# A change to a kernel

A Trainium2 kernel in Tile. Each change is traced through the code before it is run; then its result is given, and at the end why.

## The inputs

From the reference program:

~~~python
kernel_name = 'mk_decoder_postln_d2_seqx_r4_229e72'
~~~

The reference program's inputs, by name, type and shape:

~~~text
x: float32 [4, 512, 256]
ctx_1024: float32 [4, 1601, 256]
fside_1xSxS2_0: float32 [1, 512, 1601]
mask_BxS2_if1: int32 [4, 1601]
L0_attn_theta_K: float32 [256, 256]
L0_attn_theta_V: float32 [256, 256]
L0_attn_theta_Q: float32 [256, 256]
L0_attn_W0: float32 [256, 256]
L0_attn_b0: float32 [256]
L0_xattn_W1: float32 [256, 256]
L0_xattn_b1: float32 [256]
L0_xattn_W2: float32 [256, 256]
L0_xattn_b2: float32 [256]
L0_ffn_Wr: float32 [256, 8]
L0_ffn_br: float32 [8]
L0_ffn_Wi: float32 [8, 256, 1024]
L0_ffn_bi: float32 [8, 1024]
L0_ffn_Wg: float32 [8, 256, 1024]
L0_ffn_bg: float32 [8, 1024]
L0_ffn_Wo: float32 [8, 1024, 256]
L0_ffn_bo: float32 [8, 256]
L0_ffn_gamma: float32 [8, 256]
L0_ffn_beta: float32 [8, 256]
L1_attn_w_qkv: float32 [768, 256]
L1_attn_w_out: float32 [256, 256]
L1_xattn_Wq: float32 [256, 256]
L1_xattn_bq: float32 [256]
L1_xattn_Wk: float32 [256, 256]
L1_xattn_bk: float32 [256]
L1_xattn_Wv: float32 [256, 256]
L1_xattn_bv: float32 [256]
L1_xattn_Wo: float32 [256, 256]
L1_xattn_bo: float32 [256]
L1_ffn_ln_gamma: float32 [256]
L1_ffn_ln_beta: float32 [256]
L1_ffn_fc1_q: int32 [256, 1024]
L1_ffn_fc1_scales: float32 [2, 1024]
L1_ffn_fc1_bias: float32 [1024]
L1_ffn_fc2_q: int32 [1024, 256]
L1_ffn_fc2_scales: float32 [8, 256]
L1_ffn_fc2_bias: float32 [256]
~~~

## The kernel

This version passes the check below. Parts that the changes do not touch are left out, as marked.

~~~python
import math
from contextlib import ExitStack, contextmanager
import concourse.bass as bass
import concourse.tile as tile
from concourse import mybir
from concourse.masks import make_identity
from concourse._compat import with_exitstack
F32 = mybir.dt.float32
I32 = mybir.dt.int32
BF16 = mybir.dt.bfloat16
AF = mybir.ActivationFunctionType
ALU = mybir.AluOpType
AX = mybir.AxisListType
PSUM = bass.MemoryType.PSUM
P = 128
B, S, D = 4, 512, 256
S2 = 1601
NT = S // P
NKT = (S2 + P - 1) // P
KLAST = S2 - (NKT - 1) * P
E, FF = 8, 1024
NF = FF // P
NH, HD = 16, 16
# ... lines 24 to 29 left out
def kn_of(kt):
    return P if kt < NKT - 1 else KLAST
@with_exitstack
def decoder(ctx: ExitStack, tc: tile.TileContext, a: dict, out: bass.AP):
    nc = tc.nc
    persist = ctx.enter_context(tc.tile_pool(name="persist", bufs=1))
    small = ctx.enter_context(tc.tile_pool(name="small", bufs=4))
    psum = {}
    @contextmanager
    def psum_stage(n, pairs=3):
        with tc.tile_pool(name=f"psA{n}", bufs=pairs, space=PSUM) as pa:
            with tc.tile_pool(name=f"psB{n}", bufs=8 - 2 * pairs, space=PSUM) as pb:
                psum["A"], psum["B"] = pa, pb
                yield
    def wide():
        return psum["A"].tile([P, 2, 512], F32, tag="wide", name="wide")
    def bank():
        return psum["B"].tile([P, 512], F32, tag="bank", name="bank")
# ... lines 48 to 59 left out
    def weight(pool, name):
        src = a[name]
        t = pool.tile([P, 2, src.shape[1]], F32, tag=name, name=name)
        nc.sync.dma_start(t, src.rearrange("(c p) n -> p c n", p=P))
        return t
    def row(pool, name):
        n = a[name].shape[0]
# ... lines 67 to 69 left out
    def column(pool, name):
        src = a[name]
        t = pool.tile([P, src.shape[1]], F32, tag=name, name=name)
# ... lines 73 to 102 left out
    def rstd_newton(mv, n=NT):
        half = small.tile([P, NT], F32, tag="half", name="half")[:, :n]
        nc.vector.tensor_scalar(half, mv[:, :, 1], 1e-5, -0.5, ALU.add, ALU.mult)
        bits = small.tile([P, NT], I32, tag="bits", name="bits")[:, :n]
        nc.vector.tensor_scalar(bits, half.bitcast(I32), 1, None, ALU.logical_shift_right)
        rs = small.tile([P, NT], F32, tag="rstd", name="rstd")[:, :n]
        nc.vector.tensor_scalar(rs.bitcast(I32), bits, -1.0, float(0x9EF759DF), ALU.mult, ALU.add)
        for _ in range(3):
            part = small.tile([P, NT], F32, tag="part", name="part")[:, :n]
            nc.vector.tensor_tensor(part, rs, half, ALU.mult)
# ... lines 113 to 144 left out
    def transposed(src):
        ps = wide()
# ... lines 147 to 160 left out
    p2in = ph2in.enter_context(tc.tile_pool(name="p2in", bufs=1))
# ... lines 162 to 164 left out
    with (
        psum_stage(2, 2),
        tc.tile_pool(name="p1w", bufs=1) as p1w,
        tc.tile_pool(name="p1", bufs=2) as p1,
        ExitStack() as ordered,
    ):
# ... lines 171 to 179 left out
        ps = wide()
# ... lines 181 to 184 left out
        ps = bank()
        mm(ps[:, :D], [(ones, b0)])
        nc.vector.tensor_copy(b0b, ps[:, :D])
        w1 = weight(p2in, "w1")
        w2T = weight(p2in, "w2T")
        b1 = column(p2in, "b1")
        b2 = column(p2in, "b2")
        fs = p2in.tile([P, NT, S2], F32, tag="fs", name="fs")
        nc.sync.dma_start(fs, a["fside"].rearrange("o (t p) k -> p (o t) k", p=P))
        def load_ctxT(pool, b):
            t = pool.tile([P, 2, S2], F32, tag="ctxT", name="ctxT")
            nc.sync.dma_start(t, a["ctxT"][b].rearrange("(c p) k -> p c k", p=P))
            return t
        KHALF = (NKT + 1) // 2
        def load_ctx(b):
            ta = p2in.tile([P, KHALF, D], F32, tag="ctxa", name="ctxa")
            nc.sync.dma_start(ta, a["ctx"][b, : KHALF * P].rearrange("(t p) d -> p t d", p=P))
            tb = p2in.tile([P, NKT - KHALF, D], F32, tag="ctxb", name="ctxb")
            n = (NKT - 1) * P
            nc.sync.dma_start(
                tb[:, : NKT - 1 - KHALF, :],
                a["ctx"][b, KHALF * P : n].rearrange("(t p) d -> p t d", p=P),
            )
            nc.sync.dma_start(tb[:KLAST, NKT - 1 - KHALF, :], a["ctx"][b, n:])
            return [ta[:, k, :] for k in range(KHALF)] + [tb[:, k, :] for k in range(NKT - KHALF)]
        ctx_first = (load_ctxT(p2in, 0), load_ctx(0))
# ... lines 211 to 226 left out
        def ttt(b):
# ... lines 228 to 230 left out
            for n, w in (("kT", thK), ("qT", thQ)):
                ps = wide()
# ... lines 233 to 236 left out
                kq.append(t)
# ... lines 238 to 242 left out
            for i in range(NT):
                blk = slice(i * P, (i + 1) * P)
                n = slice(i * P, S)
                ps = wide()
# ... lines 247 to 256 left out
            for l in range(1, NLEV):
                pt = bank()
# ... lines 259 to 262 left out
                pa = bank()
# ... lines 264 to 270 left out
                pc = bank()
# ... lines 272 to 278 left out
            def out_of(j):
                ps = bank()
# ... lines 281 to 286 left out
            for j in range(NT):
                blk = slice(j * P, (j + 1) * P)
                ps = bank()
# ... lines 290 to 298 left out
                ps = bank()
# ... lines 300 to 304 left out
            yield
            to_xT(b)
        ordered.enter_context(tc.manual_schedule())
        going, waiting, turn = [ttt(0)], [1, 2, 3], 0
        while going:
            for g in list(going):
                if next(g, going) is going:
                    going.remove(g)
            turn += 1
            if waiting and len(going) < 2 and turn >= 7:
                going.append(ttt(waiting.pop(0)))
            if turn == 9:
                clear_rows()
    stage.enter_context(psum_stage(0))
    moe_w = ExitStack()
    pmw = moe_w.enter_context(tc.tile_pool(name="pmw", bufs=2, side="right"))
    prt = moe_w.enter_context(tc.tile_pool(name="prt", bufs=1, side="right"))
    rsm = moe_w.enter_context(tc.tile_pool(name="rsm", bufs=2, side="right"))
# ... lines 323 to 329 stand in the diff
                nc.gpsimd.indirect_dma_start(
                    t, None, a[name], bass.IndirectOffsetOnAxis(ap=e, axis=0)
                )
            ts.append(t)
        return ts
    def unordered(key, inst):
        tc.declare_no_dep(inst.ins, group=key, reason="rows of their own")
        tc.add_to_no_dep_group(key, inst.ins)
    wr = weight(prt, "Wr")
    br = row(prt, "br")
    cmoe = prt.tile([P, a["c_moe"].shape[1]], F32, tag="cmoe", name="cmoe")
    nc.sync.dma_start(cmoe, a["c_moe"])
    before = prt.tile([P, P], F32, tag="before", name="before")
    nc.sync.dma_start(before, a["c_before"])
    full = prt.tile([P, P], F32, tag="full", name="full")
    nc.gpsimd.memset(full, 1.0)
    fields, at_ = {}, 0
    for name, n in (("iota", E), ("base", E), ("more", NMORE), ("upto", E * E), ("dyn", NDYN), ("p", 2)):
# ... lines 348 to 357 left out
    expert_in = ("eWi", "eWg")
# ... lines 359 to 366 left out
    def first_of(p, sel):
        m = t4("tm")
        nc.vector.tensor_reduce(m, p, AX.X, ALU.max)
        at = t48("tat")
        nc.vector.tensor_tensor(at, p, bcE(m), ALU.is_equal)
        where = t48("twh")
        nc.vector.tensor_scalar(where, at, -16.0, None, ALU.mult)
# ... lines 374 to 379 left out
    def route(b):
        ps = bank()
# ... lines 382 to 419 left out
        ps = bank()
# ... lines 421 to 440 left out
        placed.append(rows)
# ... lines 442 to 444 left out
        picks.append(ws)
# ... lines 446 to 455 left out
    def blocks_left():
        ps = bank()
# ... lines 458 to 523 left out
    VW = HD + 1
    VROW = NH * VW + HD - 1
    vd = {b: tc.dram_tile((P, NKT * VROW), F32, name=f"vd{b}") for b in (2, 3)}
    with tc.tile_pool(name="p2", bufs=2) as p2, ExitStack() as ordered:
# ... lines 528 to 530 left out
        side = p2.tile([P, 2], F32, tag="side", name="side", bufs=1)
        ps = wide()
# ... lines 533 to 535 left out
        ps = bank()
# ... lines 537 to 539 left out
        ps = wide()
# ... lines 541 to 543 left out
        ps = bank()
        for c in range(2):
            mm(ps[:, c : c + 1], [(wT[:, o, c * P : (c + 1) * P], b21[:, o : o + 1]) for o in range(2)])
        nc.vector.tensor_copy(side, ps[:, :2])
        QSCALE = 1.0 / math.sqrt(D)
        parts = ((0, 1024), (1024, S2 - 1024))
# ... lines 550 to 552 left out
        def more_columns(b):
            if b < B:
                ctxTs[b] = load_ctxT(p2 if b % 2 else p2in, b)
        def queries(b):
            q = p2.tile([P, 2, S], F32, tag="q", name="q", bufs=1)
            ps = wide()
            for o in range(2):
                mm(ps[:, o, :], [(gram[:, c, o * P : (o + 1) * P], xT[b][:, c, :]) for c in range(2)])
            for o in range(2):
                nc.vector.tensor_scalar(
                    q[:, o, :], ps[:, o, :], side[:, o : o + 1], QSCALE, ALU.add, ALU.mult
                )
            qs[b] = q
        def scored(b, t):
            blk = slice(t * P, (t + 1) * P)
            sc = p2.tile([P, S2], F32, tag="sc", name="sc")
            mx = small.tile([P, 2], F32, tag="mx", name="mx")
            for h, (k0, kw) in enumerate(parts):
                ps = wide()
# ... lines 572 to 578 left out
                nc.vector.tensor_tensor_reduce(
                    out=sc[:, k0 : k0 + kw],
                    in0=flat[:, :kw],
                    in1=fs[:, t, k0 : k0 + kw],
# ... lines 583 to 593 left out
        def turned(b, t):
            sc = scs.pop((b, t))
            pT = p2.tile([P, NKT, P], F32, tag="pT", name="pT")
            for k0 in (0, 8):
                ps = wide()
                flat = ps.rearrange("p a n -> p (a n)")
                for kt in range(k0, min(k0 + 8, NKT)):
# ... lines 601 to 606 left out
                else:
                    n = NKT - 1 - k0
                    nc.vector.tensor_copy(
                        pT[:, k0 : NKT - 1, :], flat[:, : n * P].rearrange("p (k q) -> p k q", q=P)
                    )
                    nc.vector.tensor_copy(pT[:KLAST, NKT - 1, :], flat[:KLAST, n * P : (n + 1) * P])
            pTs[b, t] = pT
        def weighted(b, t):
            pT = pTs.pop((b, t))
            if t == 0:
                rs_[b] = p2.tile([P, NT, D], F32, tag="r", name="r", bufs=1)
            ps = bank()
            mm(ps[:, :D], [(pT[: kn_of(kt), kt, :], ctxns[b][kt][: kn_of(kt)]) for kt in range(NKT)])
            rs = small.tile([P, 1], F32, tag="rs", name="rs")
            nc.vector.reciprocal(rs, sums.pop((b, t)))
# ... lines 622 to 624 left out
        def closing(b):
            r = rs_.pop(b)
            mv = moments(r)
            rs = rstd_ln(mv)
            yield
            for t in range(NT):
                nc.vector.tensor_scalar(
                    x[b][:, t, :], r[:, t, :], mv[:, t, 0:1], rs[:, t : t + 1], ALU.subtract, ALU.mult
                )
            for _ in range(2):
                yield
            to_xT(b)
            for _ in range(2):
                yield
            yield from route(b)
            if b < B - 1:
                scatter(b)
        ordered.enter_context(tc.manual_schedule())
        tc.keep_in_program_order(nc.scalar.preload_act_table_set(EXP_AND_LN))
        more_columns(1)
        queries(0)
# ... lines 646 to 679 stand in the diff
        def tail():
            if tails and next(tails[0], tails) is tails:
                tails.pop(0)
        for i in range(len(steps) + 1):
            if i + 1 < len(steps):
                b, t = steps[i + 1]
                scored(b, t)
                if t == NT - 1:
                    more_columns(b + 2)
                    if b + 1 < B:
                        queries(b + 1)
# ... lines 691 to 696 stand in the diff
                weighted(b, t)
                if t == NT - 1:
                    if b + 1 < B:
# ... lines 700 to 712 stand in the diff
        assert not tails
        wrow, xrow, count = blocks_left()
        for f in values:
            f()
        ordered.close()
        scatter(B - 1, lambda inst: unordered("xs", inst))
    ph2in.close()
    late_w, late_a = ExitStack(), ExitStack()
    plw = late_a.enter_context(tc.tile_pool(name="plw", bufs=1))
    QS = 1.0 / math.sqrt(HD)
    p4a = late_a.enter_context(tc.tile_pool(name="p4a", bufs=1))
    mrow = tc.dram_tile((4 * B, S2), F32, name="mrow")
    live = p4a.tile([P, 4 * B], F32, tag="live", name="live")
    liveb = p4a.tile([P, B, 2], F32, tag="liveb", name="liveb")
    bob = p4a.tile([P, D], F32, tag="bob", name="bob")
    def const(pool, name, shape, queue):
        t = pool.tile(shape, F32, tag=name, name=name)
        queue.dma_start(t, a[name])
        return t
    qd = [tc.dram_tile((NH * 32, S), F32, name=f"qd{b}") for b in range(B)]
    ksd = [tc.dram_tile((NH * 32, S), F32, name=f"ksd{b}") for b in range(B)]
    kcd = [tc.dram_tile((NH * 32, S2), F32, name=f"kcd{b}") for b in range(B)]
    def by_head(t):
        return t.rearrange("(h r) n -> h r n", r=32)
    def behind(t, rows):
        nc.scalar.dma_start(by_head(t)[:, HD:, :], a[rows].rearrange("(h r) n -> h r n", r=HD))
    def group_tiles(pool, name, n):
# ... lines 740 to 750 stand in the diff
        for name in ("qkvQ", "qkvK", "xaQ", "xaK", "qkvV", "xaV", "outP", "xaO"):
            W[name] = weight(plw, name)
        bqc = column(plw, "bq")
        bkc = column(plw, "bk")
        bvc = column(plw, "bv")
        bo_x = row(plw, "xa_bo")
        def halves(kind, m):
            return (m,) if kind == "first" else (2 * m, 2 * m + 1)
        def weights_of(block, name, h):
            kind, m = block
            hs = halves(*block)
            if h < len(hs):
                e = m if kind == "first" else wrow[:, hs[h] : hs[h] + 1]
                loaded.setdefault((block, name), []).extend(
                    load_expert(e, (name,), p3 if name == "eWo" else pmw)
                )
        def rows_of(block):
            kind, m = block
            xb = p3.tile([P, 2, D], F32, tag="xb", name="xb", bufs=3)
            if kind == "first":
# ... lines 771 to 773 left out
            else:
                for h in range(2):
                    at = xrow[:, 2 * m + h : 2 * m + h + 1]
                    nc.gpsimd.indirect_dma_start(
                        xb[:, h, :], None, xs, bass.IndirectOffsetOnAxis(ap=at, axis=0)
                    )
            loaded[block, "x"] = xb
        def turned(block):
            xb = loaded[block, "x"]
            ps = bank()
# ... lines 784 to 791 left out
            loaded[block, "xT"] = xbT
        def first_half(block, nxt):
            xbT = loaded.pop((block, "xT"))
            g = p3.tile([P, NF, BLK], F32, tag="g", name="g")
            for name, func in (("eWi", AF.Gelu), ("eWg", AF.Sigmoid)):
                ws = loaded.pop((block, name))
                for i in range(2):
# ... lines 799 to 804 left out
                    pv = wide().rearrange("p a (h n) -> p (a h) n", n=width)
                    dst = part
                    if func == AF.Sigmoid:
                        dst = p3.tile([P, 4, BLK], F32, tag="sg", name="sg")
                        dst = dst.rearrange("p f (h n) -> p (f h) n", n=width)
                    for k, f in enumerate(fs_):
                        mm(
                            pv[:, k, :],
                            [
                                (w[:, c * FF + f * P : c * FF + (f + 1) * P], xbT[:, c, cols])
                                for c in range(2)
                            ],
                        )
                    for k, f in enumerate(fs_):
                        bias = w[:, 2 * FF + f : 2 * FF + f + 1]
                        nc.scalar.activation(dst[:, k, :], pv[:, k, :], func, bias=bias)
                    if func == AF.Sigmoid:
                        nc.vector.tensor_tensor(part, part, dst, ALU.mult)
# ... lines 823 to 829 stand in the diff
            pv = ps.rearrange("p (h d) -> p h d", d=D)
            r = p3.tile([P, 2, D], F32, tag="rb", name="rb")
            for h in range(2):
                wo = wos[h % len(wos)]
                blk = slice(h * P, (h + 1) * P)
                mm(pv[:, h, :], [(g[:, f, blk], wo[:, f * D : (f + 1) * D]) for f in range(NF)])
                if len(wos) == 1 and h == 0:
                    continue
                hs = slice(0 if len(wos) == 1 else h, h + 1)
                k = hs.stop - hs.start
                nc.vector.tensor_tensor(r[:, hs], pv[:, hs], xb[:, hs], ALU.add)
                bo, gam, bet = (
                    wo[:, None, (NF + q) * D : (NF + q + 1) * D].to_broadcast([P, k, D]) for q in range(3)
                )
                nc.vector.tensor_tensor(r[:, hs], r[:, hs], bo, ALU.add)
                mv = moments(r[:, hs], k)
                rs = rstd_of(mv, eps12, k)
                for q in range(k):
                    nc.vector.tensor_scalar(
                        r[:, hs.start + q, :], r[:, hs.start + q, :], mv[:, q, 0:1], rs[:, q : q + 1],
                        ALU.subtract, ALU.mult,
                    )
                eng = nc.gpsimd if nxt else nc.vector
                eng.tensor_tensor(r[:, hs], r[:, hs], gam, ALU.mult)
                eng.tensor_tensor(r[:, hs], r[:, hs], bet, ALU.add)
                row = m * BLK if kind == "first" else E * BLK + (2 * m + h) * P
# ... lines 856 to 866 stand in the diff
            nc.scalar.dma_start(later, a["c_later"])
            ready["later"] = p4a.tile([P, 2 * P], BF16, tag="later", name="later")
            yield
            nc.gpsimd.tensor_copy(ready["later"], later)
            qt, ks = ready["qt"], ready["ks"] = [group_tiles(p4a, n, S) for n in ("qt", "ks")]
            at = qt + ks
            for i, k0 in enumerate(range(0, S2, 512)):
                kw = min(512, S2 - k0)
                for h in range(2):
                    nc.scalar.dma_start(at[2 * i + h][:, :kw], a["ctxT"][0, h * P : (h + 1) * P, k0 : k0 + kw])
            yield
            for i, k0 in enumerate(range(0, S2, 512)):
                kw = min(512, S2 - k0)
                if i < B - 1:
                    pair = [xT[1 + i][:, h, :] for h in range(2)]
                else:
                    pair = [p4a.tile([P, kw], F32, tag=f"turn{h}", name=f"turn{h}") for h in range(2)]
                for t, name in zip(pair, ("c_cos", "c_sin")):
                    nc.scalar.dma_start(t, a[name][:, k0 : k0 + kw])
                ready["turn", i] = pair
            yield
            for b in range(B):
                behind(qd[b], "c_rowq")
                behind(ksd[b], "c_rowks")
                yield
            for b in range(B):
                behind(kcd[b], "c_rowkc")
                yield
            ngs = ready["ngs"] = []
            for i in range(2 * NT):
                t = p4a.tile([P, 4, 32], F32, tag=f"ng{i}", name=f"ng{i}")
# ... lines 898 to 904 stand in the diff
                kw = min(401, S2 - k0)
                mi = p3.tile([4 * B, 401], I32, tag="mi", name="mi", bufs=1)[:, :kw]
                for b in range(B):
                    nc.sync.dma_start(
                        mi[4 * b : 4 * b + 4, :], a["mask"][b, k0 : k0 + kw].partition_broadcast(4)
                    )
                mf = p3.tile([4 * B, 401], F32, tag="mf", name="mf", bufs=1)[:, :kw]
                nc.vector.tensor_scalar(mf, mi, 0.0, MASKED, ALU.is_equal, ALU.mult)
                nc.sync.dma_start(mrow[:, k0 : k0 + kw], mf)
                nc.vector.tensor_reduce(any_[:, c : c + 1], mf, AX.X, ALU.max)
                yield
            for b in range(B):
                nc.scalar.dma_start(
                    by_head(kcd[b])[:, HD + 4, :], mrow[4 * b].partition_broadcast(NH)
                )
            yield
            left = p3.tile([4 * B, 1], F32, tag="left", name="left", bufs=1)
# ... lines 922 to 928 left out
            ps = bank()
            mm(ps[:, : 4 * B], [(ones16, dia)])
            nc.vector.tensor_copy(live, ps[:, : 4 * B])
            for b in range(B):
                nc.vector.tensor_scalar(liveb[:, b, :], bqc, live[:, 4 * b : 4 * b + 1], None, ALU.mult)
            yield
            ps = bank()
            mm(ps[0:1, :D], [(bvc[:, c : c + 1], W["xaO"][:, c, :]) for c in range(2)])
            nc.vector.tensor_tensor(bo_x, bo_x, ps[0:1, :D], ALU.add)
            yield
            ps = bank()
            mm(ps[:, :D], [(ones, bo_x)])
            nc.vector.tensor_copy(bob, ps[:, :D])
        loaded, ready = {}, {}
        for e in range(2):
            for name, t in zip(expert_in, expert_first[e]):
                loaded[("first", e), name] = [t]
        first_loads = set(loaded)
        def run(blocks, work):
# ... lines 948 to 968 stand in the diff
        def beside():
            ready["total"] = nc.values_load(count[0:1, 0:1], min_val=0, max_val=NDYN)
            yield from attention_first()
        more = beside()
        ordered.enter_context(tc.manual_schedule())
        run(blocks, more)
        for _ in more:
            pass
        ordered.close()
        def rest(m):
            if m < NDYN // 2:
                with tc.If(ready["total"] > 2 * m):
                    with tc.manual_schedule():
                        run([("more", m)], iter(()))
                    rest(m + 1)
        rest(11)
    moe_w.close()
    stage.close()
    with ExitStack() as s4:
        p4c = s4.enter_context(tc.tile_pool(name="p4c", bufs=1))
        p4 = s4.enter_context(tc.tile_pool(name="p4", bufs=2))
        ps2 = s4.enter_context(tc.tile_pool(name="ps2", bufs=3, space=PSUM))
        ps1 = s4.enter_context(tc.tile_pool(name="ps1", bufs=4, space=PSUM))
        psv = s4.enter_context(tc.tile_pool(name="psv", bufs=1, space=PSUM))
        s4.enter_context(tc.manual_schedule())
        LEAD = 4
        chunks = [(k, min(512, S2 - k)) for k in range(0, S2, 512)]
        NBIG = S2 // 512
        TAIL = S2 - NBIG * 512
        alone = []
        def spare():
# ... lines 1000 to 1008 stand in the diff
        def from_rows(tiles, dram, g):
            nc.sync.dma_start(tiles[g], dram[g * P : (g + 1) * P, :])
        units = [(b, g, cross) for cross in (False, True) for b in range(B) for g in range(NG)]
        index = {u: i for i, u in enumerate(units)}
        extras = [[] for _ in range(len(units) + 3)]
        quiet = [[] for _ in range(len(units) + 3)]
        starts = [[] for _ in range(len(units) + 3)]
        state = {}
        def raw_tile():
            return p4.tile([P, S + 1], F32, tag="raw", name="raw", bufs=4)[:, :S]
        def combined(b):
            ws = picks[b]
            def gather(y, t, k):
                i = (2 * b + k) * NT + t
                nc.gpsimd.indirect_dma_start(
                    y, None, ys, bass.IndirectOffsetOnAxis(ap=yrows[:, i : i + 1], axis=0)
                )
# ... lines 1026 to 1058 left out
        def self_rows(b, c):
# ... lines 1060 to 1065 left out
            def rows():
                for g in (2 * c, 2 * c + 1):
                    from_rows(kself, ksd[b], g)
                    from_rows(qt, qd[b], g)
            return [lambda: item("qkvK", ksd[b], 1.0), lambda: item("qkvQ", qd[b], QS)], rows
        def self_values(b):
            def item(k):
                ps = one()[:, :D]
                mm(ps, [(xT[b][:, c, k * P : (k + 1) * P], W["qkvV"][:, c, :]) for c in range(2)])
                dst = vself[b % 2][:, k, : NH * VW].rearrange("p (h r) -> p h r", r=VW)
                nc.scalar.copy(dst[:, :, :HD], ps.rearrange("p (h r) -> p h r", r=HD))
            return [lambda k=k: item(k) for k in range(NT)]
        def rotated(raw, n, ks, eng, tables=None):
            cos, sin = tables or (cosT[:, ks], sinT[:, ks])
            swp = p4.tile([P, S + 1], F32, tag="swp", name="swp")[:, :S]
            nc.vector.stream_shuffle(swp[:, :n], raw[:, :n], [i ^ 1 for i in range(32)])
            eng.tensor_tensor(raw[:, :n], raw[:, :n], cos[:, :n], ALU.mult)
            eng.tensor_tensor(swp[:, :n], swp[:, :n], sin[:, :n], ALU.mult)
            eng.tensor_tensor(raw[:, :n], raw[:, :n], swp[:, :n], ALU.add)
        going = []
        def flush(n):
            while len(going) > n:
                going.pop(0)()
        stream, chunk_tiles = [], []
        def chunk(n):
            while len(chunk_tiles) < min(n + 2, len(stream)):
# ... lines 1092 to 1097 left out
                chunk_tiles.append(t)
            return [chunk_tiles[n][:, h, :] for h in range(2)]
        def context(b, keys, values, here=None):
            def key(src, i, c, eng):
# ... lines 1102 to 1107 left out
                rotated(raw, kw, slice(k0, k0 + kw), eng, ready["turn", i] if here else None)
                going.append(lambda: to_rows(kcd[b], c, k0, kw, raw[:, :kw]))
            def value(src, k):
                kn, c0 = kn_of(k), (k % 4) * P
                ps = one()[:, :D]
                mm(ps[:kn], [(src()[c][:, c0 : c0 + kn], W["xaV"][:, c, :]) for c in range(2)])
                dst = vals[b % 2][:kn, k, : NH * VW].rearrange("p (h r) -> p h r", r=VW)
                nc.scalar.copy(dst[:, :, :HD], ps[:kn].rearrange("p (h r) -> p h r", r=HD))
            items = []
            for i in sorted({*keys, *values}):
                if here is None:
                    src = lambda n=len(stream): chunk(n)
                    stream.append((b, i))
                else:
                    src = lambda i=i: here[2 * i : 2 * i + 2]
                eng = nc.gpsimd if here is None else nc.vector
                if i in keys:
                    items += [lambda s=src, i=i, c=c: key(s, i, c, eng) for c in range(2)]
                if i in values:
                    items += [lambda s=src, k=k: value(s, k) for k in range(4 * i, min(4 * i + 4, NKT))]
            return items
        def cross_queries(b, c):
            def item():
# ... lines 1131 to 1137 left out
                going.append(lambda: to_rows(qd[b], c, 0, S, raw))
            def rows():
                flush(0)
                for g in (2 * c, 2 * c + 1):
                    from_rows(qt, qd[b], g)
# ... lines 1143 to 1145 left out
        def slot1(u, s):
            b, g, cross = u
            heads = (2, 3) if s % 2 == 0 else (0, 1)
# ... lines 1149 to 1152 left out
            kt = (kcross if cross else kself)[g]
            tiles = [
                (j, slice(j * 32, j * 32 + 32), ps1.tile([P, 512], F32, tag="one", name="one"))
                for j in heads
            ]
            if cross and i == 0:
                for t in range(NT):
                    for j, rows, ps in tiles:
                        mm(
                            ps[:, t * TAIL : (t + 1) * TAIL],
                            [(qt[g][rows, t * P : (t + 1) * P], kt[rows, NBIG * 512 :])],
# ... lines 1164 to 1174 left out
            for j, rows, ps in tiles:
                mm(ps, [(qt[g][rows, t * P : (t + 1) * P], kt[rows, c * 512 : (c + 1) * 512])])
            def reduce():
                for j, rows, ps in tiles:
                    if cross:
                        nc.vector.tensor_reduce(pm[:, t, j, c : c + 1], ps, AX.X, ALU.max)
                    else:
                        nc.vector.tensor_tensor_reduce(
                            out=ps,
                            in0=ps,
                            in1=diagq[:, 384 - t * P : 896 - t * P],
# ... lines 1186 to 1191 left out
                if s % 2 == 1 and c == (NBIG - 1 if cross else 0):
                    nc.vector.tensor_reduce(
                        ngs[(index[u] % 2) * NT + t][:, :, HD],
# ... lines 1195 to 1200 left out
        def subtracted(u):
            pt = one()
            for t in range(NT):
                ng = ngs[(index[u] % 2) * NT + t]
# ... lines 1205 to 1208 left out
            nc.vector.tensor_tensor(q2, qt[u[1]], pt, ALU.add)
            state["q2", u] = q2
        def scores(u, k, half, h):
            b, g, cross = u
            kn = kn_of(k) if cross else P
            kt, q2 = (kcross if cross else kself)[g], state["q2", u]
            ps = one() if u == units[-1] and half else spare()
            rows = slice((2 * half + h) * 32, (2 * half + h) * 32 + 32)
# ... lines 1217 to 1220 left out
        def exponents(u, k, half, pair):
            kn = kn_of(k) if u[2] else P
            ex = p4.tile([P, 2, S], F32, tag="ex", name="ex", bufs=4)
            if not u[2]:
                for ps in pair:
                    nc.tensor.matmul(
                        ps[:, k * P : (k + 1) * P], later_[:, :P], later_[:, P:], start=False, stop=True
# ... lines 1228 to 1230 left out
            state["ex", u, k, half] = ex
        def weighted(u, k, q0=0, q1=S):
            b, g, cross = u
            kn = kn_of(k) if cross else P
            n = NKT if cross else NT
            if k == 0 and q0 == 0:
                state["po"] = psv.tile([P, 512], F32, tag="po", name="po")
            for j in range(4):
                ex = state["ex", u, k, j // 2]
                c0 = (4 * g + j) * VW
                nc.tensor.matmul(
                    state["po"][j * 32 : j * 32 + 32, q0:q1],
                    (vals if cross else vself)[b % 2][:kn, k, c0 : c0 + 32],
# ... lines 1244 to 1249 left out
        def finish(u):
# ... lines 1251 to 1253 left out
            if g == 0:
                state["at"] = p4.tile([P, NT, D], F32, tag="at", name="at", bufs=1)
            at = state["at"]
            def divided():
# ... lines 1258 to 1262 left out
                nc.vector.reciprocal(rd, pv[:, :, :, HD])
                nc.vector.tensor_tensor(
                    at[:, :, g * 64 : (g + 1) * 64].rearrange("p t (j r) -> p t j r", r=HD),
                    pv[:, :, :, :HD],
                    rd[:, :, :, None].to_broadcast([P, NT, 4, HD]),
# ... lines 1268 to 1273 left out
            def turned(c):
# ... lines 1275 to 1277 left out
                for t in range(NT):
                    nc.tensor.transpose(
                        pt[:, t * P : (t + 1) * P], at[:, t, c * P : (c + 1) * P], ident
# ... lines 1281 to 1314 left out
        def dequantized(i):
            first, m = i < 4, i % 4
            def load():
                q = p4.tile([P, S + 1], I32, tag="raw", name="raw", bufs=4)[:, :S]
                sc = p4.tile([P, S + 1], F32, tag="swp", name="swp")[:, :S]
                if first:
# ... lines 1321 to 1332 left out
            def multiply():
                if first:
                    f1[m] = p4a.tile([P, S + 1], F32, tag=f"ks{m}", name=f"f1{m}")[:, :S]
                    dst = f1[m]
                else:
                    if m % 2 == 0:
                        t = p4a.tile([P, NT, NH * VW + HD - 1], F32, tag=f"vs{m // 2}", name=f"f2{m}")
# ... lines 1340 to 1342 left out
                q, sc = state.pop(("fc", i))
# ... lines 1344 to 1347 left out
        def bias_out():
            b2 = state["b2"] = p4a.tile([P, D], F32, tag="bob", name="b2")
# ... lines 1350 to 1373 left out
        def block(b):
            hidden = []
            def chunk_of(f):
                if not hidden:
                    if b % 2 == 0:
                        for g in range(3):
                            t = p4c.tile([P, S2 + 1], F32, tag=f"kc{g}", name=f"h{g}")
# ... lines 1381 to 1386 left out
            def first(f):
# ... lines 1388 to 1416 left out
            return [lambda f=f: first(f) for f in range(NF)], [lambda t=t: second(t) for t in range(NT)]
# ... lines 1418 to 1434 left out
        for b in range(1, B):
            i = index[b - 1, 0, False]
            summed, normal, turn = combined(b)
# ... lines 1438 to 1442 left out
            for c in range(2):
                items, rows = self_rows(b, c)
                extras[i + 1 + 2 * c] += (turn if c == 0 else []) + items
                starts[i + 2 + 2 * c].append(rows)
            extras[i + 2] += self_values(b)
        for b in range(B):
            i = index[b - 1, 0, True] if b else index[B - 1, 0, False]
            for c in range(2):
                items, rows = cross_queries(b, c)
                extras[i + (1 if b else 0) + 2 * c] += items
                starts[i + 2 + 2 * c].append(rows)
            for g in range(NG):
                starts[i + 1 + g].append(lambda b=b, g=g: from_rows(kcross, kcd[b], g))
        fetch, add, turn = combined(0)
        values1 = context(1, (), range(4))
        keys1 = context(1, range(4), ())
        chunk(0)
        vals.append(values_tile(p4c, "v1", NKT))
        for f in fetch:
            f()
        for f in first_sums:
            f()
        for f in context(0, (), range(4), here=qt + kself):
            f()
        nc.scalar.preload_act_table_set(EXP_AND_LN)
# ... lines 1468 to 1476 stand in the diff
        flush(0)
        for i, (n0, n1) in enumerate(((0, 4), (4, 6), (6, 7), (7, 8))):
            extras[i] = ([k1_, q1_, rows1] if i == 0 else []) + keys1[n0:n1] + extras[i]
        later = [context(2, range(4), ()), context(3, range(4), ())]
        for b in (2, 3):
            starts[index[b - 1, 1, True]].append(
                lambda b=b: nc.sync.dma_start(vals[b % 2].rearrange("p k r -> p (k r)"), vd[b])
            )
        for b, work in enumerate(later):
            for g in range(NG):
                n = -(-len(work) // (NG - g))
                extras[index[b, g, True]] += work[:n]
                work = work[n:]
        nothing = lambda: None
        quiet[index[1, 0, True]].append(bias_out)
        for b in range(B - 1):
            i = index[b, NG - 1, True] + 2
            steps, turn = block_input(b)
            quiet[i] += steps[:-1]
            extras[i + 1] += turn
            quiet[i + 2].append(steps[-1])
# ... lines 1498 to 1502 left out
        for i, u in enumerate(units):
            for f in starts[i]:
                f()
            nk = NKT if u[2] else NT
            work = extras[i]
            ran = 0
            alone.append(u)
            while done["n"] < ends1[u] + LEAD:
# ... lines 1511 to 1519 left out
            for k in range(nk):
                behind = (u, k - 1)
                if k == 0:
                    behind = (units[i - 1], (NKT if units[i - 1][2] else NT) - 1) if i else None
                filled = ran < len(work) and ran * nk < (k + 1) * len(work)
                if u == units[-1]:
                    pairs = [[scores(u, k, half, h) for h in range(2)] for half in range(2)]
                    for half in range(2):
                        next1()
                        exponents(u, k, half, pairs[half])
                        if quiet[i]:
                            quiet[i].pop(0)()
                    weighted(*behind)
                for half in range(2 if u != units[-1] else 0):
                    first = scores(u, k, half, 0)
                    reduce = next1()
                    exponents(u, k, half, (first, scores(u, k, half, 1)))
                    reduce()
                    if quiet[i]:
                        quiet[i].pop(0)()
                    if behind is None:
                        pass
                    elif not filled:
                        weighted(*behind, half * 256, half * 256 + 256)
                    elif half == 0:
                        weighted(*behind)
                while filled and ran < len(work) and ran * nk < (k + 1) * len(work):
                    work[ran]()
                    ran += 1
            while ran < len(work):
                work[ran]()
                ran += 1
            while quiet[i]:
                quiet[i].pop(0)()
        weighted(units[-1], NKT - 1)
        def ending():
            for work in (extras[len(units)], quiet[len(units)]):
                while work:
                    work.pop(0)()
                    yield
            steps, turn = block_input(B - 1, rstd_newton)
            for f in steps[:-1] + turn + steps[-1:]:
                f()
                yield
        firsts, seconds = zip(*(block(b) for b in range(B)))
        rest = ending()
        for work in (firsts[0], firsts[1], seconds[0], firsts[2], seconds[1], firsts[3], seconds[2], seconds[3]):
            if work is firsts[3]:
                for _ in rest:
                    pass
            for f in work:
                f()
                next(rest, None)
# ... lines 1573 to 1587 left out
def _constants():
# ... lines 1589 to 1596 left out
    lev.append(s <= t)
# ... lines 1598 to 1613 left out
    ks = np.zeros((4, 16, S), f)
    kc = np.zeros((4, 16, S2), f)
    blk = np.arange(S) // P
    for j in range(1, NT):
        q[:, j] = np.where(blk < j, f(-10000.0), f(0.0))
        ks[:, j] = blk == j
    q[:, 4] = 1.0
    ks[:, 0] = 1.0
    kc[:, 0] = 1.0
    c["c_rowq"], c["c_rowks"], c["c_rowkc"] = (np.tile(m.reshape(64, -1), (NG, 1)) for m in (q, ks, kc))
    inv = (f(1.0) / np.power(f(10000.0), np.arange(0, HD, 2, dtype=f) / f(HD))).astype(f)
    fr = (np.arange(S2, dtype=f)[:, None] * inv[None, :]).astype(f)
    em = np.concatenate([fr, fr], 1).T
    sgn = np.where(np.arange(HD) % 2 == 0, -1.0, 1.0)[:, None].astype(f)
# ... lines 1628 to 1630 left out
def _arrange(v):
    qkv = v["L1_attn_w_qkv"]
    o = {
# ... lines 1634 to 1650 left out
        "eWi": _expert_in(v["L0_ffn_Wi"], v["L0_ffn_bi"]),
        "eWg": _expert_in(v["L0_ffn_Wg"], v["L0_ffn_bg"]),
        "eWo": _expert_out(v["L0_ffn_Wo"], v["L0_ffn_bo"], v["L0_ffn_gamma"], v["L0_ffn_beta"]),
# ... lines 1654 to 1676 left out
def kernel(**inputs):
# ... lines 1678 to 1683 left out
    for name, v in arranged.items():
        v = np.ascontiguousarray(v)
        arrays[f"in_{name}"] = v
        aps[name] = nc.dram_tensor(f"in_{name}", v.shape, mybir.dt.from_np(v.dtype), kind="ExternalInput").ap()
# ... lines 1688 to 1692 left out
~~~

## The check

Each version is built for the chip and then run in the instruction-level simulator with its race detector on. The run must end, and the outputs must be finite and agree with the reference within bounds. A version can fail by a data race, a semaphore race, a deadlock, NaN or inf, wrong values, a read of memory that it has not written, or a refusal by the build. The simulator fills memory that was never written with NaN and refuses most reads of bytes that still belong to an earlier tile. Tile gives a tile its slot at its first write; tiles of one tag take their slots in the order in which the code first writes them, while other ready work may be reordered; a deadlock over slots is found when the kernel is built.

## Change 1, to the kernel above

~~~diff
--- before.py
+++ after.py
@@ -323,7 +323,9 @@
     def load_expert(e, names, pool):
         ts = []
         for name in names:
-            t = pool.tile([P, a[name].shape[1]], F32, tag=name, name=name)
+            t = pool.tile(
+                [P, a[name].shape[1]], F32, tag=name, name=name, bufs=3 if name == "eWo" else 2
+            )
             if isinstance(e, int):
                 nc.sync.dma_start(t, a[name][e * P : (e + 1) * P, :])
             else:
@@ -646,34 +648,34 @@
         scored(*steps[0])
         tails = []
         xaV = weight(p2, "xaV")
-        values, places = [], {}
-        def rows_of_values():
-            big = p2in.tile([P, NT * S2], F32, tag="fs", name="v23")
-            rest = p2in.tile([P, KHALF * D], F32, tag="ctxa", name="v2")
-            for i in range(NKT):
-                places[3, i] = big[:, i * VROW : (i + 1) * VROW]
-                j = NKT + i
-                places[2, i] = (
-                    big[:, j * VROW : (j + 1) * VROW] if i < 9 else rest[:, (i - 9) * VROW : (i - 8) * VROW]
-                )
-            for b_ in (2, 3):
-                nc.vector.memset(places[b_, NKT - 1], 0.0)
-            for t in (big[:, : 22 * VROW], rest[:, : 4 * VROW]):
-                t = t.rearrange("p (k r) -> p k r", r=VROW)
-                nc.vector.memset(t[:, :, NH * VW :], 0.0)
-                heads = t[:, :, : NH * VW].rearrange("p k (h r) -> p k h r", r=VW)
-                nc.vector.memset(heads[:, :, :, HD : HD + 1], 1.0)
+        values, places, halves = [], {}, []
+        def rows_of_values(first):
+            name, tag, n = ("v23", "fs", 22) if first else ("v2", "ctxa", 4)
+            t = p2in.tile([P, NT * S2 if first else KHALF * D], F32, tag=tag, name=name)
+            for i in range(n):
+                at = (3, i) if first and i < NKT else (2, i - NKT) if first else (2, 9 + i)
+                places[at] = t[:, i * VROW : (i + 1) * VROW]
+            nc.vector.memset(places[3 if first else 2, NKT - 1], 0.0)
+            t = t[:, : n * VROW].rearrange("p (k r) -> p k r", r=VROW)
+            nc.vector.memset(t[:, :, NH * VW :], 0.0)
+            heads = t[:, :, : NH * VW].rearrange("p k (h r) -> p k h r", r=VW)
+            nc.vector.memset(heads[:, :, :, HD : HD + 1], 1.0)
         def value(b, k):
             kn = kn_of(k)
-            ps = bank()[:, :D]
+            if not halves or len(halves) == 2:
+                halves[:] = [wide()]
+            else:
+                halves.append(halves[0])
+            ps = halves[0][:, len(halves) - 1, :D]
             mm(ps[:kn], [(ctxTs[b][:, c, k * P : k * P + kn], xaV[:, c, :]) for c in range(2)])
             dst = places[b, k][:kn, : NH * VW].rearrange("p (h r) -> p h r", r=VW)
             nc.scalar.copy(dst[:, :, :HD], ps[:kn].rearrange("p (h r) -> p h r", r=HD))
-            if b == 2 and k == NKT - 1:
+            if (b, k) == (2, 8):
                 nc.sync.dma_start(vd[2][:, : 9 * VROW], big_of(2, 0, 9))
+            if (b, k) == (3, NKT - 1):
+                nc.sync.dma_start(vd[3], big_of(3, 0, NKT))
+            if (b, k) == (2, NKT - 1):
                 nc.sync.dma_start(vd[2][:, 9 * VROW :], big_of(2, 9, NKT))
-            if b == 3 and k == NKT - 1:
-                nc.sync.dma_start(vd[3], big_of(3, 0, NKT))
         def big_of(b, k0, k1):
             first = places[b, k0]
             return bass.AP(first.tensor, first.offset, [first.ap[0], [1, (k1 - k0) * VROW]])
@@ -691,6 +693,8 @@
             tail()
             if i < len(steps):
                 turned(*steps[i])
+            else:
+                rows_of_values(True)
             tail()
             if i > 0:
                 b, t = steps[i - 1]
@@ -700,13 +704,14 @@
                         ctxns[b + 1] = load_ctx(b + 1)
                     tails.append(closing(b))
             tail()
-        values = [lambda b=b, k=k: value(b, k) for b in (2, 3) for k in range(NKT)]
-        for n in (0, 4, 0, 0, 0, 12, 0, 0, 0, 0, 0):
-            if n == 4:
+        order = [(2, k) for k in range(9)] + [(3, k) for k in range(NKT)]
+        order += [(2, k) for k in range(9, NKT)]
+        values = [lambda b=b, k=k: value(b, k) for b, k in order]
+        for n in (3, 0, 0, 0, 0, 0, 6, 0, 0, 0, 0, 0):
+            if len(values) < len(order):
                 tail()
-                rows_of_values()
-            else:
-                tail()
+            if len(values) == len(order) - 3 and len(places) == 22:
+                rows_of_values(False)
             for f in values[:n]:
                 f()
             values = values[n:]
@@ -740,11 +745,11 @@
         return [
             pool.tile([P, n + 1], F32, tag=f"{name}{g}", name=f"{name}{g}")[:, :n] for g in range(NG)
         ]
-    def values_tile(pool, name, n):
+    def values_tile(pool, name, n, eng=nc.gpsimd):
         t = pool.tile([P, n, NH * VW + HD - 1], F32, tag=name, name=name)
-        nc.gpsimd.memset(t[:, :, NH * VW :], 0.0)
+        eng.memset(t[:, :, NH * VW :], 0.0)
         heads = t[:, :, : NH * VW].rearrange("p k (h r) -> p k h r", r=VW)
-        nc.gpsimd.memset(heads[:, :, :, HD : HD + 1], 1.0)
+        eng.memset(heads[:, :, :, HD : HD + 1], 1.0)
         return t
     with tc.tile_pool(name="p3", bufs=2) as p3, ExitStack() as ordered:
         W = {}
@@ -823,7 +828,7 @@
                     if nxt and (nxt, name) not in first_loads:
                         weights_of(nxt, name, i)
             loaded[block, "g"] = g
-        def second_half(block, nxt, after):
+        def second_half(block, nxt, after, outs):
             wos, g, xb = (loaded.pop((block, n)) for n in ("eWo", "g", "x"))
             kind, m = block
             ps = bank()
@@ -856,11 +861,9 @@
                 nc.sync.dma_start(
                     ys[row : row + k * P, :].rearrange("(h p) d -> p h d", p=P), r[:, hs]
                 )
-                for half in range(2) if len(wos) == 1 else (h,):
-                    if nxt:
-                        weights_of(nxt, "eWo", half)
             if after:
                 rows_of(after)
+            outs(len(wos))
         def attention_first():
             ready["diagq"] = const(p4a, "c_diagq", [P, 896], nc.scalar)
             later = p3.tile([P, 2 * P], F32, tag="c_later", name="c_later", bufs=1)
@@ -898,7 +901,6 @@
                 nc.gpsimd.memset(t, 0.0)
                 ngs.append(t)
             ready["vself"] = [values_tile(p4a, f"vs{i}", NT) for i in range(2)]
-            ready["vals"] = [values_tile(p4a, "v0", NKT)]
             yield
             any_ = p3.tile([4 * B, 4], F32, tag="any", name="any", bufs=1)
             for c, k0 in enumerate(range(0, S2, 401)):
@@ -948,21 +950,30 @@
             get = lambda i: blocks[i] if i < len(blocks) else None
             for b in blocks[:2]:
                 rows_of(b)
-            for name in ("eWi", "eWg", "eWo"):
+            for name in ("eWi", "eWg"):
                 for h in range(2):
                     if (blocks[0], name) not in first_loads:
                         weights_of(blocks[0], name, h)
+            ahead = [(b, h) for b in blocks for h in range(len(halves(*b)))]
+            taken = [0]
+            def outs(free):
+                taken[0] -= free
+                while ahead and taken[0] < 3:
+                    b, h = ahead.pop(0)
+                    weights_of(b, "eWo", h)
+                    taken[0] += 1
+            outs(0)
             turned(blocks[0])
             for i, b in enumerate(blocks):
                 first_half(b, get(i + 1))
                 if get(i + 1):
                     turned(get(i + 1))
                 if i:
-                    second_half(blocks[i - 1], b, get(i + 2))
+                    second_half(blocks[i - 1], b, get(i + 2), outs)
                 elif get(2):
                     rows_of(get(2))
                 next(work, None)
-            second_half(blocks[-1], None, None)
+            second_half(blocks[-1], None, None, outs)
         order = "ffmfmfmmfmfmmfmfmm" + "m" * 1
         counts = {"f": iter(range(E)), "m": iter(range(NDYN // 2))}
         blocks = [({"f": "first", "m": "more"}[k], next(counts[k])) for k in order]
@@ -1000,9 +1011,11 @@
             return ps2.tile([P, 512], F32, tag="s2", name="s2")
         def one():
             return spare() if alone else ps1.tile([P, 512], F32, tag="one", name="one")
-        diagq, later_, qt, kself, ngs, vself, vals = (
-            ready[k] for k in ("diagq", "later", "qt", "ks", "ngs", "vself", "vals")
+        diagq, later_, qt, kself, ngs, vself = (
+            ready[k] for k in ("diagq", "later", "qt", "ks", "ngs", "vself")
         )
+        pv0 = s4.enter_context(tc.tile_pool(name="pv0", bufs=1, side="right"))
+        vals = [values_tile(pv0, "v0", NKT, nc.vector)]
         kcross = group_tiles(p4c, "kc", S2)
         def to_rows(dram, c, k0, kw, src):
             nc.sync.dma_start(by_head(dram)[8 * c : 8 * c + 8, :HD, k0 : k0 + kw], src)
@@ -1468,9 +1481,9 @@
         keys0 = context(0, range(4), (), here=qt + kself)
         (k0_, q0_), rows0 = self_rows(0, 0)
         (k1_, q1_), rows1 = self_rows(0, 1)
-        for f in keys0[0:2] + values1 + add + keys0[4:6] + turn:
+        for f in keys0[0:2] + values1[:8] + add + values1[8:] + turn + keys0[4:6]:
             f()
-        for f in (k0_, q0_, rows0, *self_values(0), *keys0[2:4], *keys0[6:8]):
+        for f in (k0_, q0_, rows0, *keys0[2:4], *keys0[6:8], *self_values(0)):
             f()
         cosT = const(p4c, "c_cos", [P, S2], nc.sync)
         sinT = const(p4c, "c_sin", [P, S2], nc.sync)
~~~

### Trace

1. The diff, hunk by hunk.
 - `load_expert`: `bufs=3` for tag `eWo`, 2 for the others.
 - `rows_of_values(first)`: tags `fs` and `ctxa` of `p2in` are filled in two calls. `value` takes half of a `wide` PSUM pair instead of a `bank`. The DMA triggers to `vd` move.
 - Main loop: `rows_of_values(True)` runs at `i == len(steps)`.
 - Tail loop: new order of 26 values, with counts `(3,0,0,0,0,0,6,0,...)`.
 - `values_tile` gains `eng`.
 - `second_half` and `run`: eWo loads go through `outs` and the counter `taken`.
 - `v0` leaves `p4a` for a new right-side pool `pv0`, with its memsets on VectorE.
 - The items before the attention units are reordered.

2. eWo slots. Order is f f m f m f m m ... A `first` block uses one tile, a `more` block two, and `ahead` lists them in block order.
 - First trip: `outs(0)` loads f0, f1, m0h0, so taken=3. `second_half(f0)` ends with `outs(1)`: taken 2, m0h1 loaded. After f1, f2 is loaded; m0 holds both its tiles.
 - Middle, the pair `mm`: before the first of them three tiles are out, two of its own and h0 of the next. Its `outs(2)` leaves 1, then loads h1 of the next block and one more. Thus `loaded.pop((block, "eWo"))` always finds a full list.
 - Last: `ahead` is empty and the loop in `outs` stops. In `rest(m)`, `run` has one block: `outs(0)` loads two, and `outs(2)` loads nothing.

3. Could a load wait for a slot that a later instruction frees? `outs(len(wos))` is the last line of `second_half`, after the matmuls and the `gam`/`bet` operations that read `wo`. A fourth tile is first written only after its slot's last reader has been issued. The GpSimd queue carries both the gam/bet work and the indirect load, in that order. No wait points forward.

4. Do indirect eWo loads read `wrow` early? `weights_of` uses `wrow[:, hs[h] : hs[h] + 1]`. `blocks_left()` returns `wrow` in the `p2` section, before `p3` opens. The index is written first.

5. Value storage. VROW = 16*17+15 = 287.
 - First call: 22*287 = 6314 of NT*S2 = 6404 columns. Rows 0..12 are (3,0..12) and rows 13..21 are (2,0..8).
 - Second call: 4*287 = 1148 of 7*256 = 1792 columns, giving (2,9..12).
 - The k=12 rows, only 65 of whose partitions receive values, are zeroed by `memset(places[3 if first else 2, NKT - 1], 0.0)`. The pads and the ones columns are set afterwards. Each later DMA therefore reads written bytes in every partition.

6. Does `rows_of_values(True)` overwrite `fs` under a reader? `scored` runs one step ahead, so the last `scored` is at i = len(steps)-1-1. The new call at i = len(steps) follows every reader. For `ctxa`, the second call comes after the loop, where the last `weighted` has been issued. Tile orders both reuses through the release of the earlier tile.

7. Tail loop by hand.
 - Trip 1: 26 values remain, so no `tail()`; values (2,0),(2,1),(2,2) run and 23 remain.
 - Trip 2: `len(values) < len(order)` gives a tail; 23 == 26-3 and `len(places) == 22`, so `rows_of_values(False)` runs. `places` becomes 26 and the condition cannot hold again.
 - Trip 7: six more values, up to (2,8), all from the first tile.
 - The other 17 run after `blocks_left()`, and (2,9) comes there, long after its memsets.
 Twelve trips with one skipped make 11 tails, the same number as the old tuple's 11 entries; `assert not tails` sees the same count.

8. PSUM. Values 1 and 2 use indices 0 and 1 of one pair; value 3 opens a new pair and value 4, on trip 7, fills its second half. The pair stays occupied through six tails.
 - Is there a slot cycle? `psum_stage(0)` has `pairs=3`, and the six tails call `to_xT(3)` once and enter `route`, whose printed tiles are `bank()`. `transposed` takes one `wide()` in the printed line, which leaves slots. The rest of `to_xT` is left out.
 - Bank safety: each half [P,512] fp32 is exactly 2 KiB, one bank. ScalarE reading half 0 while TensorE writes half 1 touches different banks. The Trainium skill's PSUM page makes a collision a matter of one bank and quadrant, and one group's first matmul clears only its own bank.
 - 26 values make 13 pairs, so no half is left over.

9. DMA triggers. At (2,8), `big_of(2,0,9)` covers rows 13..21, all written by then. At (3,12), rows 0..12 are complete. At (2,12), the four rows of `ctxa` are complete. The later ScalarE writes hit rows not in the first DMA.

10. The name `halves` is a list at first and later `def halves(kind, m)` in the same function scope. Does `value` meet the function? All values run in `for f in values` before the `p3` section redefines the name, and `run` calls it only after the def. The clash never takes effect.

11. `pv0`. Row size is 13*287*4 = 14924 bytes per partition; `p4a` loses the same amount, while `p3` gains one eWo tile of 2816*4 = 11264. The space during `p3` shrinks and that of the last phase is unchanged in total. The right side was emptied by `moe_w.close()`, and Tile orders the VectorE memset against the earlier tiles there. VectorE memset into SBUF is legal. `vals[0]` exists before `context(0, ...)` runs, and `vals.append` makes index 1. Whether an unseen line still names `v0` in `p4a` cannot be told from the print.

12. Reordered start. keys0[0:2] read qt0, qt1; keys0[4:6] read kself0, kself1; rows0 rewrites exactly those four. Both groups still precede `k0_, q0_, rows0`. keys0[2:4] and keys0[6:8] read the other four tiles, which `rows1` fills later from `extras[0]`. Rotation tables for i=2 lie in xT[3], while `turn` belongs to batch 0. `self_values(0)` needs xT[0], and `turn` still precedes it. values1 keeps its stream order across the split at 8, the first two chunks.

13. Weighing: the riskiest new access is the half-filled `wide` pair held over six tails; it closes with three pair slots and a single printed `wide()` per transpose. The second is eWo prefetch, closed by `outs` following the readers. Left-out lines on raw tiles remain a small doubt. The forecast is a pass.

Verdict before the run: it passes the check (chance of passing: 82 in 100).

### Result

The version passed the check.

## Why change 1 passed

A near version deadlocked:

~~~text
DeadlockException: Deadlock detected!
Tile eWo_3058 (needed by I-3061, InstDMACopy from kernel.py::332) is waiting for a slot of tag 'eWo' (without tag= or offset=, a tile's tag is its name) of pool 'p3' (bufs=3); all of that tag's slots are held by eWo_2972, eWo_2974, eWo_3054.
If the tiles on a line above must be live at the same time, raise bufs= for their tag or give some of them another tag.
  line 1697, in kernel: with tile.TileContext(nc) as tc:
~~~

From that version to this one:

~~~diff
--- before.py
+++ after.py
@@ -829,5 +829,5 @@
                         weights_of(nxt, name, i)
             loaded[block, "g"] = g
-        def second_half(block, nxt, after):
+        def second_half(block, nxt, after, outs):
             wos, g, xb = (loaded.pop((block, n)) for n in ("eWo", "g", "x"))
             kind, m = block
@@ -864,6 +864,5 @@
             if after:
                 rows_of(after)
-                for h in range(2):
-                    weights_of(after, "eWo", h)
+            outs(len(wos))
         def attention_first():
             ready["diagq"] = const(p4a, "c_diagq", [P, 896], nc.scalar)
@@ -952,9 +951,17 @@
             for b in blocks[:2]:
                 rows_of(b)
-            for b in blocks[:2]:
-                for name in ("eWi", "eWg", "eWo") if b is blocks[0] else ("eWo",):
-                    for h in range(2):
-                        if (b, name) not in first_loads:
-                            weights_of(b, name, h)
+            for name in ("eWi", "eWg"):
+                for h in range(2):
+                    if (blocks[0], name) not in first_loads:
+                        weights_of(blocks[0], name, h)
+            ahead = [(b, h) for b in blocks for h in range(len(halves(*b)))]
+            taken = [0]
+            def outs(free):
+                taken[0] -= free
+                while ahead and taken[0] < 3:
+                    b, h = ahead.pop(0)
+                    weights_of(b, "eWo", h)
+                    taken[0] += 1
+            outs(0)
             turned(blocks[0])
             for i, b in enumerate(blocks):
@@ -963,11 +970,9 @@
                     turned(get(i + 1))
                 if i:
-                    second_half(blocks[i - 1], b, get(i + 2))
+                    second_half(blocks[i - 1], b, get(i + 2), outs)
                 elif get(2):
                     rows_of(get(2))
-                    for h in range(2):
-                        weights_of(get(2), "eWo", h)
                 next(work, None)
-            second_half(blocks[-1], None, None)
+            second_half(blocks[-1], None, None, outs)
         order = "ffmfmfmmfmfmmfmfmm" + "m" * 1
         counts = {"f": iter(range(E)), "m": iter(range(NDYN // 2))}
~~~

The likeliest place to break was the `eWo` tag, with three slots (`bufs=3`), one tile per `first` block and two per `more` block. Order "ffm..." opens f0, f1, m0.

The near version loads f0 and f1 for `blocks[:2]`, then at i = 0 both halves of m0 through `weights_of(get(2), "eWo", h)`. That makes four tiles before `second_half` of f0, called at i = 1, has read any. The message fits: `eWo_3058` waits while `eWo_2972`, `eWo_2974` and `eWo_3054` hold all slots; these are likely m0's second half against f0, f1 and m0's first half. The waiting load is an indirect one on the GpSimd queue. Since `eng = nc.gpsimd if nxt else nc.vector`, f0's gam/bet operations, which read `wo`, come behind it on that queue, so f0 is likely never released.

Here `while ahead and taken[0] < 3` stops after f0, f1, m0h0. `outs(len(wos))` follows every reader in `second_half`, so m0h1 is loaded only after f0's readers are issued. The rule is the message's: a tile waits while all slots of its tag are held. The build found it, so no near program reached a chip.

The trace in hindsight. The forecast was right. Steps 2 and 3 decided it: counting f0, f1, m0h0 as three, placing m0h1 after `outs(1)`, and putting gam/bet ahead of the indirect load on GpSimd. Those are the points where the near version differs.

The recounts hold: 6314 of 6404 columns, 1148 of 1792, eleven tails, 13 pairs, 14924 and 11264 bytes.

Step 13 ranks the half-filled `wide` pair above the `eWo` prefetch; the near run shows the prefetch was the place that broke. Step 8 rested on the left-out rest of `to_xT` and `route`, step 11 on unseen right-side and `v0` lines, step 13's doubt about raw tiles on unseen lines. The pass settles those doubts for the build and simulator.

To carry over. When a prefetch inside a `tc.manual_schedule()` region runs further ahead through a tag with a fixed number of slots, count the tiles taken before the first block's readers are issued, with blocks of different size, and check that each load beyond the slot count follows those of the readers that are on its own queue.
